# A change to a kernel

A Trainium2 kernel in raw Bass. Each change is traced through the code before it is run; then its result is given, and at the end why.

## The reference

~~~python
import numpy as np
import jax
import jax.numpy as jnp
def _softmax(x, axis=-1):
    return jax.nn.softmax(x, axis=axis)
def _gelu(x):
    return jax.nn.gelu(x, approximate=True)
def _silu(x):
    return jax.nn.silu(x)
def _sigmoid(x):
    return jax.nn.sigmoid(x)
def _layernorm(x, axis=-1, eps=1e-05):
    m = jnp.mean(x, axis=axis, keepdims=True)
    v = jnp.var(x, axis=axis, keepdims=True)
    return (x - m) / jnp.sqrt(v + eps)
def _scatter_add(tgt, idx, src, axis=0):
    return tgt.at[idx].add(src)
def _segment_sum(src, seg, n):
    return jax.ops.segment_sum(src, seg, n)
kernel_name = 'mk_adj_preln_d1_adj_r2_415518'
def setup_inputs(seed: int=0):
    np.random.seed(seed)
    _w = jnp.asarray
    def _rec_inputs():
        import jax
        import jax.numpy as jnp
        _gk = jax.random.key(seed)
        x = -0.0005207 + 1.001 * jax.random.normal(jax.random.fold_in(_gk, 1), (8192, 256), jnp.float32)
        _a = jax.random.bernoulli(jax.random.fold_in(_gk, 2), 0.000976562, (8192, 8192))
        _a = jnp.logical_or(_a, jnp.eye(8192, dtype=bool))
        _af = _a.astype(jnp.float32)
        _af = _af * jax.random.uniform(jax.random.fold_in(_gk, 3), (8192, 8192), jnp.float32, 0.05, 1)
        adj = _af
        return (x, adj)
    x, adj = _rec_inputs()
    def _L0_gnn_setup():
        import jax, jax.numpy as jnp
        import numpy as np
        N = 2048
        IN_F = 256
        OUT_F = 256
        key = jax.random.key(seed)
        k1, k2, k3, k4 = jax.random.split(key, 4)
        x = jax.random.normal(k1, (N, IN_F), dtype=jnp.float32)
        adj = jax.random.uniform(k2, (N, N), dtype=jnp.float32)
        bound = 1.0 / np.sqrt(IN_F)
        W = jax.random.uniform(k3, (OUT_F, IN_F), minval=-bound, maxval=bound, dtype=jnp.float32)
        b = jax.random.uniform(k4, (OUT_F,), minval=-bound, maxval=bound, dtype=jnp.float32)
        return {'x': x, 'adj': adj, 'W': W, 'b': b}
    _L0_gnn_all = _L0_gnn_setup()
    _L0_gnn_in = {k: v for k, v in _L0_gnn_all.items() if k in ('W', 'b')}
    del _L0_gnn_all
    return {'x': x, 'adj': adj, 'L0_gnn_W': _L0_gnn_in['W'], 'L0_gnn_b': _L0_gnn_in['b']}
def reference(x, adj, L0_gnn_W, L0_gnn_b):
    import jax
    import jax.numpy as jnp
    def _L0_gnn_ref(x, adj, W, b):
        import jax, jax.numpy as jnp
        import numpy as np
        N = 2048
        IN_F = 256
        OUT_F = 256
        adj_hat = adj + jnp.eye(adj.shape[0], dtype=adj.dtype)
        d = 1.0 / jnp.sqrt(adj_hat.sum(axis=1))
        norm_adj = d[:, None] * adj_hat * d[None, :]
        h = norm_adj @ x
        return h @ W.T + b
    h = jnp.maximum(_layernorm(x, axis=-1), 0.0)
    x = x + _L0_gnn_ref(h, adj, L0_gnn_W, L0_gnn_b)
    return x
_drawn_inputs = setup_inputs
def setup_inputs(seed=0):
    import zlib
    import numpy as np
    out = dict(_drawn_inputs(seed))
    spreads = {}
    factors = {}
    for name, (base, spread) in spreads.items():
        noise = np.random.default_rng([zlib.crc32(name.encode()), seed]).standard_normal(out[name].shape)
        drawn = base * np.exp(spread * noise) if base else spread * noise
        out[name] = jnp.asarray(drawn.astype(out[name].dtype))
    for name, factor in factors.items():
        out[name] = (out[name] * factor).astype(out[name].dtype)
    return out
~~~

## The kernel

This version passes the check below.

~~~python
from contextlib import ExitStack
import concourse.bass as bass
from concourse import mybir
P = 128
N = 8192
F = 256
R = 512
C = R // P
BLOCKS = N // R
GROUP = 4
GROUPS = BLOCKS // GROUP
BODY = 4
AHEAD = C * BODY
ROW_BODIES = BLOCKS // BODY
LN_EPS = 1e-5
GW = 2 * F + 2
SUMMED = F + 2
SUM4, MIX4, MUL4 = "NNNN", "TNTN", "TTTT"
PASS1_LOOPS = [[(SUM4, 2), (SUM4, 2)], [(MIX4, 1), (MIX4, 1), (SUM4, 2)],
               [(MIX4, 2), (MIX4, 2)], [(MIX4, 2), (MUL4, 2)]]
class Phase:
    def __init__(self, second, group, loops, bodies_before, t_before, rows_before, acc_before):
        self.second, self.group, self.loops = second, group, loops
        self.row0 = GROUP * group
        self.bodies = sum(n for _, n in loops)
        self.t_units = sum(kind.count("T") * n for kind, n in loops)
        self.n_units = sum(kind.count("N") * n for kind, n in loops)
        self.t_first = GROUP * group if second else 0
        self.n_first = GROUP * group
        self.bodies_before, self.t_before = bodies_before, t_before
        self.rows_before, self.acc_before = rows_before, acc_before
    def loop(self, k, row):
        found = []
        for j in (range(1) if k == 0 else range(1, len(self.loops))):
            before = self.loops[:j]
            found.append((*self.loops[j], self.bodies_before + self.bodies * row + sum(n for _, n in before),
                          sum(n * what.count("T") for what, n in before),
                          sum(n * what.count("N") for what, n in before)))
        return found
    def at(self, row):
        return self.row0 + row
def phases():
    found, bodies, t, rows, acc = [], 0, 0, 0, 0
    plans = [(False, g, PASS1_LOOPS[g]) for g in range(GROUPS)]
    plans += [(True, g, [(MUL4, 1), (MUL4, GROUPS - g - 1)][:GROUPS - g]) for g in range(GROUPS)]
    for second, g, loops in plans:
        ph = Phase(second, g, loops, bodies, t, rows, acc)
        found.append(ph)
        bodies += GROUP * ph.bodies
        t += GROUP * ph.t_units
        rows += GROUP
        acc += GROUP if ph.t_units else 0
    return found
def each_row(eng, plan, step):
    for ph, behind in zip(plan, [*plan[1:], None]):
        with eng.Fori(0, GROUP - 1) as row:
            step(ph, row, ph, row + 1)
        step(ph, GROUP - 1, behind, 0)
def gnn_kernel(nc, x_rows, adj_t, adj_n, w_t, bias, out_rows):
    f32, f32r = mybir.dt.float32, mybir.dt.float32r
    ALU, ACT, AX = mybir.AluOpType, mybir.ActivationFunctionType, mybir.AxisListType.X
    PHASES = phases()
    FIRST, SECOND = PHASES[:GROUPS], PHASES[GROUPS:]
    base_dram = nc.dram_tensor("base_dram", (BLOCKS, P, C, F), f32)
    ctx = ExitStack()
    with ctx:
        def sb(name, shape, dt=f32):
            return ctx.enter_context(nc.sbuf_tensor(name, shape, dt))
        def pb(name, shape):
            return ctx.enter_context(nc.psum_tensor(name, shape, f32))
        def sem(name):
            return ctx.enter_context(nc.semaphore(name))
        G = sb("G", [P, N // P, GW], f32r)
        raw = [sb(f"raw{s}", [P, C, R]) for s in range(BODY)]
        a_hi = sb("a_hi", [P, C, R], f32r)
        a_lo = sb("a_lo", [P, C, R], f32r)
        wt = sb("wt", [P, 2, F])
        bias_all = sb("bias_all", [P, F])
        ident = sb("ident", [P, P])
        zeros = sb("zeros", [P, P], f32r)
        minus_half = sb("minus_half", [P, C])
        x_in = sb("x_in", [P, C, F])
        x_bias = sb("x_bias", [P, C, F])
        h = sb("h", [P, C, F])
        h_t = sb("h_t", [P, 2, R])
        stats = sb("stats", [P, C, 6])
        meanvar = sb("meanvar", [P, C, 2])
        var_eps = sb("var_eps", [P, C])
        rstd = sb("rstd", [P, C])
        newton = sb("newton", [P, C])
        sums = sb("sums", [P, C, BLOCKS])
        total = sb("total", [P, C])
        d_row = sb("d_row", [P, C])
        d_all = sb("d_all", [P, N // P])
        part = sb("part", [P, C, SUMMED])
        g_all = sb("g_all", [P, C, F])
        base_in = x_in
        scaled = h
        result = g_all
        acc = pb("acc", [P, 2 * C, 512])
        tr_ps = acc[:, C:C + 2, :]
        g_ps = acc[:, C + 2:C + 4, :]
        raw_in = [sem(f"raw_in{s}") for s in range(BODY)]
        act_done = sem("act_done")
        dve_done = sem("dve_done")
        tile_used = sem("tile_used")
        const_in = sem("const_in")
        ident0 = sem("ident0")
        const_ready = sem("const_ready")
        x_here = sem("x_here")
        x_free = sem("x_free")
        stats_ready = sem("stats_ready")
        pool_step = sem("pool_step")
        h_ready = sem("h_ready")
        tr_ready = sem("tr_ready")
        ht_ready = sem("ht_ready")
        g_ready = sem("g_ready")
        g_used = sem("g_used")
        act_sums = sem("act_sums")
        sums_free = sem("sums_free")
        total_ready = sem("total_ready")
        d_ready = sem("d_ready")
        stats_step = sem("stats_step")
        g_added = sem("g_added")
        G_ready = sem("G_ready")
        base_ready = sem("base_ready")
        base_stored = sem("base_stored")
        base_here = sem("base_here")
        acc_free = sem("acc_free")
        scaled_ready = sem("scaled_ready")
        out_ready = sem("out_ready")
        out_stored = sem("out_stored")
        pool_gate = sem("pool_gate")
        dve_gate = sem("dve_gate")
        def gate(eng, signal):
            eng.sem_inc(signal, 1)
        block = ctx.enter_context(nc.Block())
        @block.sync
        def _(sp):
            sp.dma_start(wt[:, :, :], w_t).then_inc(const_in, 16)
            sp.dma_start(bias_all[:, :], bias[0:1, :].broadcast_to([P, F])).then_inc(const_in, 16)
            def load(ph, row, kind, body, t0, n0, i):
                t, n = t0 + i * kind.count("T"), n0 + i * kind.count("N")
                for s, what in enumerate(kind):
                    unit = BODY * body + s
                    sp.wait_ge(act_done, C * unit + C)
                    sp.wait_ge(dve_done, C * unit + C)
                    if what == "T":
                        src = adj_t[bass.ds(ph.at(row), 1), bass.ds(ph.t_first + t, 1), :, :, :]
                        t = t + 1
                    else:
                        src = adj_n[bass.ds(ph.at(row), 1), bass.ds(ph.n_first + n, 1), :, :, :]
                        n = n + 1
                    sp.dma_start(raw[s][:, :, :], src.rearrange("a b p c j -> (a b p) c j")).then_inc(raw_in[s], 16)
            for ph in PHASES:
                with sp.Fori(0, GROUP) as row:
                    if not ph.second:
                        sp.wait_ge(x_free, ph.at(row) + 1)
                        sp.dma_start(x_in[:, :, :], x_rows[bass.ds(ph.at(row), 1), :, :, :].rearrange(
                            "a p c f -> (a p) c f")).then_inc(x_here, 16)
                    for k in range(2):
                        for kind, count, body, t0, n0 in ph.loop(k, row):
                            with sp.Fori(0, count) as i:
                                load(ph, row, kind, body + i, t0, n0, i)
        @block.gpsimd
        def _(pool):
            pool.memset(ident[:, :], 0.0).then_inc(ident0, 1)
            pool.memset(minus_half[:, :], -0.5)
            pool.memset(zeros[:, :].bitcast(f32), 0.0)
            pool.memset(G[:, :, F:F + 2].bitcast(f32), 1.0)
            pool.wait_ge(ident0, 1)
            pool.affine_select(out=ident[:, :], in_=ident[:, :], compare_op=ALU.not_equal, fill=1.0, base=0,
                               pattern=[[-1, P]], channel_multiplier=1).then_inc(const_ready, 1)
            pool.wait_ge(const_ready, 1)
            pool.wait_ge(const_in, 32)
            NORM_STEPS, ROW_STEPS = 6, 10
            def rsqrt(step, out, v):
                step(pool.tensor_tensor(out, v, minus_half[:, :], ALU.pow))
                step(pool.tensor_tensor(newton[:, :], out, out, ALU.mult))
                step(pool.tensor_tensor(newton[:, :], newton[:, :], v, ALU.mult))
                step(pool.tensor_scalar(newton[:, :], newton[:, :], -0.5, 1.5, ALU.mult, ALU.add))
                return pool.tensor_tensor(out, out, newton[:, :], ALU.mult)
            bias_c = bias_all[:, :].rearrange("p (a f) -> p a f", a=1).broadcast_to([P, C, F])
            def normalise(at, step, first_one=False):
                pool.wait_ge(stats_ready, at + 1)
                gate(pool, pool_gate)
                step(pool.tensor_scalar(var_eps[:, :], meanvar[:, :, 1], LN_EPS, None, ALU.add))
                step(rsqrt(step, rstd[:, :], var_eps[:, :]))
                if not first_one:
                    pool.wait_ge(tr_ready, at)
                    gate(pool, pool_gate)
                for c in range(C):
                    last = pool.tensor_scalar(h[:, c, :], x_in[:, c, :], meanvar[:, c, 0:1], rstd[:, c:c + 1],
                                              ALU.subtract, ALU.mult)
                last.then_inc(h_ready, 1)
            def add_bias():
                pool.tensor_tensor(x_bias[:, :, :], x_in[:, :, :], bias_c, ALU.add).then_inc(x_free, 1)
            def first(ph, row, behind, row_behind):
                done = [0]
                at = ph.at(row)
                def step(ins):
                    done[0] += 1
                    ins.then_inc(pool_step, 1)
                    pool.wait_ge(pool_step, NORM_STEPS + at * ROW_STEPS + done[0])
                    gate(pool, pool_gate)
                pool.wait_ge(total_ready, at + 1)
                rsqrt(step, d_row[:, :], total[:, :]).then_inc(d_ready, 1)
                if not behind.second:
                    normalise(behind.at(row_behind), step)
                pool.wait_ge(base_ready, at + 1)
                gate(pool, pool_gate)
                pool.dma_start(base_dram[bass.ds(at, 1), :, :, :].rearrange("a p c f -> (a p) c f"),
                               x_bias[:, :, :]).then_inc(base_stored, 16)
                pool.wait_ge(base_stored, 16 * at + 16)
                if not behind.second:
                    add_bias()
                    assert done[0] == ROW_STEPS
            def second(ph, row, behind, row_behind):
                at = ph.at(row)
                pool.wait_ge(out_ready, at + 1)
                gate(pool, pool_gate)
                pool.dma_start(base_in[:, :, :], base_dram[bass.ds(at, 1), :, :, :].rearrange(
                    "a p c f -> (a p) c f")).then_inc(base_here, 16)
                pool.wait_ge(out_ready, at + 2)
                gate(pool, pool_gate)
                pool.dma_start(out_rows[bass.ds(at, 1), :, :, :].rearrange("a p c f -> (a p) c f"),
                               result[:, :, :]).then_inc(out_stored, 16)
                pool.wait_ge(out_stored, 16 * at + 16)
            at_start = [0]
            def start_step(ins):
                at_start[0] += 1
                ins.then_inc(pool_step, 1)
                pool.wait_ge(pool_step, at_start[0])
            normalise(0, start_step, True)
            add_bias()
            assert at_start[0] == NORM_STEPS
            each_row(pool, PHASES, lambda ph, *rest: (second if ph.second else first)(ph, *rest))
        @block.scalar
        def _(act):
            act.sem_inc(act_done, AHEAD)
            def units(ph, row, kind, body, t0, n0, i):
                t = ph.t_before + ph.t_units * row + t0 + i * kind.count("T")
                n = n0 + i * kind.count("N")
                for s, what in enumerate(kind):
                    act.wait_ge(raw_in[s], 16 * (body + 1))
                    if what == "T":
                        for b in range(C):
                            act.wait_ge(tile_used, C * t + b + 1)
                            nc.scalar.copy(a_hi[:, b, :], raw[s][:, b, :]).then_inc(act_done, 1)
                        t = t + 1
                    else:
                        for c in range(C // 2):
                            nc.scalar.activation(raw[s][:, c, :], raw[s][:, c, :], ACT.Copy,
                                                 accum_out=sums[:, c, bass.ds(n, 1)]).then_inc(act_done, 2)
                        n = n + 1
            def loops(ph, row, k):
                for kind, count, body, t0, n0 in ph.loop(k, row):
                    if k == 0 and not ph.second:
                        act.wait_ge(sums_free, ph.at(row) + 1)
                    with act.Fori(0, count) as i:
                        units(ph, row, kind, body + i, t0, n0, i)
            def step(ph, row, behind, row_behind):
                at = ph.at(row)
                loops(ph, row, 1)
                if not ph.second:
                    act.wait_ge(tr_ready, at + 1)
                    nc.scalar.activation(h_t[:, 0, :], tr_ps[:, 0, :], ACT.Relu)
                    nc.scalar.activation(h_t[:, 1, :], tr_ps[:, 1, :], ACT.Relu).then_inc(ht_ready, 1)
                if behind:
                    loops(behind, row_behind, 0)
                if ph.second:
                    act.wait_ge(tile_used, C * (ph.t_before + ph.t_units * (row + 1)) + C)
                    act.wait_ge(out_ready, at + 1)
                    for c in range(C):
                        nc.scalar.activation(scaled[:, c, :], acc[:, bass.ds(C * (row % 2) + c, 1), F:2 * F], ACT.Copy,
                                             scale=d_all[:, bass.ds(C * at + c, 1)]).then_inc(scaled_ready, 1)
            loops(PHASES[0], 0, 0)
            each_row(act, PHASES, step)
        @block.vector
        def _(dve):
            dve.sem_inc(dve_done, AHEAD)
            dve.sem_inc(acc_free, C)
            for buffer_free in (x_free, g_used, sums_free, out_ready):
                dve.sem_inc(buffer_free, 1)
            def units(ph, row, kind, body, t0, n0, i):
                n = n0 + i * kind.count("N")
                for s, what in enumerate(kind):
                    if what == "T":
                        for b in range(C):
                            dve.wait_ge(act_done, AHEAD + C * (BODY * body + s) + b + 1)
                            nc.vector.tensor_tensor(a_lo[:, b, :], raw[s][:, b, :], a_hi[:, b, :].bitcast(f32),
                                                    ALU.subtract).then_inc(dve_done, 1)
                    else:
                        dve.wait_ge(raw_in[s], 16 * (body + 1))
                        nc.vector.tensor_reduce(sums[:, C // 2:C, bass.ds(n, 1)], raw[s][:, C // 2:C, :], AX,
                                                ALU.add).then_inc(dve_done, C)
                        n = n + 1
            def loops(ph, row, k):
                for kind, count, body, t0, n0 in ph.loop(k, row):
                    with dve.Fori(0, count) as i:
                        units(ph, row, kind, body + i, t0, n0, i)
            def statistics(at):
                dve.wait_ge(x_here, 16 * at + 16)
                for c in range(C):
                    last = nc.vector.bn_stats(stats[:, c, :], x_in[:, c, :])
                last.then_inc(stats_step, 1)
                dve.wait_ge(stats_step, at + 1)
                gate(dve, dve_gate)
                for c in range(C):
                    last = nc.vector.bn_aggr(meanvar[:, c, :], stats[:, c, :])
                last.then_inc(stats_ready, 1)
            def row_sums(ph, row):
                row_done = AHEAD + C * BODY * (ph.bodies_before + ph.bodies * (row + 1))
                dve.wait_ge(act_done, row_done)
                dve.wait_ge(dve_done, row_done)
                nc.vector.tensor_reduce(total[:, :], sums[:, :, 0:ph.n_units], AX, ALU.add).then_inc(sums_free, 1)
                dve.wait_ge(sums_free, ph.at(row) + 2)
                if ph.t_units:
                    dve.wait_ge(tile_used, C * (ph.t_before + ph.t_units * (row + 1)) + C)
                    for c in range(C):
                        nc.vector.tensor_copy(part[:, c, :], acc[:, c, 0:SUMMED]).then_inc(acc_free, 1)
                    dve.wait_ge(acc_free, C * (ph.acc_before + row + 2))
                    nc.vector.scalar_tensor_tensor(out=total[:, :], in0=part[:, :, F], scalar=1.0, in1=total[:, :],
                                                   op0=ALU.add, op1=ALU.add).then_inc(total_ready, 1)
                else:
                    nc.vector.tensor_scalar(total[:, :], total[:, :], 1.0, None, ALU.add).then_inc(total_ready, 1)
            def finish_first(ph, row):
                at = ph.at(row)
                dve.wait_ge(d_ready, at + 1)
                nc.vector.tensor_copy(d_all[:, bass.ds(C * at, C)], d_row[:, :])
                dve.wait_ge(g_ready, at + 1)
                for c in range(C):
                    g_c = g_ps[:, c // 2, F * (c % 2):F * (c % 2) + F]
                    nc.vector.tensor_scalar(g_all[:, c, :], g_c, d_row[:, c:c + 1], None, ALU.mult)
                    last = nc.vector.tensor_scalar(G[:, bass.ds(C * at + c, 1), 0:F], g_c, d_row[:, c:c + 1], None, ALU.mult)
                last.then_inc(g_used, 1)
                dve.wait_ge(g_used, at + 2)
                nc.vector.tensor_tensor(G[:, bass.ds(C * at, C), F + 2:GW], g_all[:, :, :],
                                        G[:, bass.ds(C * at, C), 0:F].bitcast(f32), ALU.subtract).then_inc(G_ready, 1)
                if ph.t_units:
                    nc.vector.tensor_tensor(g_all[:, :, :], g_all[:, :, :], part[:, :, 0:F], ALU.add).then_inc(g_added, 1)
                    dve.wait_ge(g_added, ph.acc_before + row + 1)
                dve.wait_ge(x_free, at + 2)
                for c in range(C):
                    last = nc.vector.scalar_tensor_tensor(out=x_bias[:, c, :], in0=g_all[:, c, :],
                                                          scalar=d_row[:, c:c + 1], in1=x_bias[:, c, :],
                                                          op0=ALU.mult, op1=ALU.add)
                last.then_inc(base_ready, 1)
            def finish_second(ph, row):
                at = ph.at(row)
                dve.wait_ge(base_here, 16 * at + 16)
                for c in range(C):
                    dve.wait_ge(scaled_ready, C * at + c + 1)
                    nc.vector.scalar_tensor_tensor(out=scaled[:, c, :], in0=acc[:, bass.ds(C * (row % 2) + c, 1), 0:F],
                                                   scalar=d_all[:, bass.ds(C * at + c, 1)], in1=scaled[:, c, :],
                                                   op0=ALU.mult, op1=ALU.add).then_inc(acc_free, 1)
                dve.wait_ge(acc_free, C * (ph.acc_before + row + 2))
                nc.vector.tensor_tensor(result[:, :, :], scaled[:, :, :], base_in[:, :, :],
                                        ALU.add).then_inc(out_ready, 1)
            def step(ph, row, behind, row_behind):
                loops(ph, row, 1)
                if not ph.second:
                    row_sums(ph, row)
                    if not behind.second:
                        statistics(behind.at(row_behind))
                if behind:
                    loops(behind, row_behind, 0)
                (finish_second if ph.second else finish_first)(ph, row)
            statistics(0)
            loops(PHASES[0], 0, 0)
            each_row(dve, PHASES, step)
        @block.tensor
        def _(pe):
            pe.sem_inc(tile_used, C)
            pe.wait_ge(const_ready, 1)
            pe.wait_ge(const_in, 32)
            def mm(out, stationary, moving, start=False):
                return nc.tensor.matmul(out, stationary, moving, start=start, stop=False, skip_group_check=True)
            def open_banks(bank, freed):
                for c in range(C):
                    pe.wait_ge(acc_free, freed + c + 1)
                    mm(acc[:, bank + c, 0:2], zeros[:, :], zeros[:, 0:2], start=True)
            def products(ph, kind, bank, body, t):
                for s in [s for s, what in enumerate(kind) if what == "T"]:
                    for b in range(C):
                        Gb = G[:, bass.ds(C * (ph.t_first + t) + b, 1), :]
                        pe.wait_ge(dve_done, AHEAD + C * (BODY * body + s) + b + 1)
                        for c in range(C):
                            hi, lo = a_hi[:, b, P * c:P * c + P], a_lo[:, b, P * c:P * c + P]
                            if ph.second:
                                mm(acc[:, bank + c, 0:F], hi, Gb[:, :, 0:F])
                                mm(acc[:, bank + c, F:2 * F], hi, Gb[:, :, F + 2:GW])
                                last = mm(acc[:, bank + c, 0:F], lo, Gb[:, :, 0:F])
                            else:
                                mm(acc[:, c, 0:SUMMED], hi, Gb[:, :, 0:SUMMED])
                                mm(acc[:, c, 0:F], hi, Gb[:, :, F + 2:GW])
                                last = mm(acc[:, c, 0:SUMMED], lo, Gb[:, :, 0:SUMMED])
                        last.then_inc(tile_used, 1)
                    t = t + 1
            def loops(ph, row, k, bank):
                for kind, count, body, t0, n0 in ph.loop(k, row):
                    if "T" in kind:
                        with pe.Fori(0, count) as i:
                            products(ph, kind, bank, body + i, t0 + i * kind.count("T"))
            for ph in FIRST:
                if ph.group:
                    pe.wait_ge(G_ready, GROUP * ph.group - 1)
                with pe.Fori(0, GROUP) as row:
                    at = ph.at(row)
                    if ph.t_units:
                        open_banks(0, C * (ph.acc_before + row))
                    loops(ph, row, 0, 0)
                    pe.wait_ge(h_ready, at + 1)
                    for k in range(2):
                        for c in range(C):
                            last = nc.tensor.transpose(tr_ps[:, k, P * c:P * c + P], h[:, c, P * k:P * k + P], ident[:, :])
                    last.then_inc(tr_ready, 1)
                    if ph.group:
                        pe.wait_ge(G_ready, GROUP * ph.group)
                    loops(ph, row, 1, 0)
                    pe.wait_ge(ht_ready, at + 1)
                    pe.wait_ge(g_used, at + 1)
                    for c in range(C):
                        for k in range(2):
                            last = nc.tensor.matmul(g_ps[:, c // 2, F * (c % 2):F * (c % 2) + F],
                                                    h_t[:, k, P * c:P * c + P], wt[:, k, :],
                                                    start=(k == 0), stop=(k == 1))
                    last.then_inc(g_ready, 1)
            pe.wait_ge(acc_free, C * (SECOND[0].acc_before + 1))
            for ph in SECOND:
                with pe.Fori(0, GROUP // 2) as pair:
                    for side in range(2):
                        row = 2 * pair + side
                        open_banks(C * side, C * (ph.acc_before + row - 1))
                        loops(ph, row, 0, C * side)
                        pe.wait_ge(G_ready, BLOCKS)
                        loops(ph, row, 1, C * side)
def kernel(x, adj, L0_gnn_W, L0_gnn_b):
    import numpy as np
    import concourse.bacc as bacc
    from concourse.bass_utils import run_bass_kernel_spmd
    x, adj = np.asarray(x), np.asarray(adj)
    W, b = np.asarray(L0_gnn_W), np.asarray(L0_gnn_b)
    x_rows = np.ascontiguousarray(x.reshape(BLOCKS, C, P, F).transpose(0, 2, 1, 3))
    adj_t = np.ascontiguousarray(adj.reshape(BLOCKS, R, BLOCKS, C, P).transpose(0, 2, 4, 3, 1))
    adj_n = np.ascontiguousarray(adj.reshape(BLOCKS, C, P, BLOCKS, R).transpose(0, 3, 2, 1, 4))
    w_t = np.ascontiguousarray(W.T.reshape(2, P, F).transpose(1, 0, 2))
    bias = np.ascontiguousarray(b.reshape(1, F))
    given = {"x_rows": x_rows, "adj_t": adj_t, "adj_n": adj_n, "w_t": w_t, "bias": bias}
    nc = bacc.Bacc("TRN2", target_bir_lowering=False, num_devices=1)
    args = [nc.dram_tensor(name, a.shape, mybir.dt.from_np(a.dtype), kind="ExternalInput").ap()
            for name, a in given.items()]
    out = nc.dram_tensor("out_rows", x_rows.shape, mybir.dt.float32, kind="ExternalOutput").ap()
    gnn_kernel(nc, *args, out)
    r = run_bass_kernel_spmd(nc, [given], core_ids=[0])
    got = r.results[0]["out_rows"]
    return np.ascontiguousarray(got.transpose(0, 2, 1, 3).reshape(N, F))
~~~

## The check

Each version is built for the chip and then run in the instruction-level simulator with its race detector on. The run must end, and the outputs must be finite and agree with the reference within bounds. A version can fail by a data race, a semaphore race, a deadlock, NaN or inf, wrong values, a read of memory that it has not written, or a refusal by the build. The simulator fills memory that was never written with NaN and refuses most reads of bytes that still belong to an earlier tile.

## Change 1, to the kernel above

~~~diff
--- before.py
+++ after.py
@@ -13,8 +13,8 @@
 AHEAD = C * BODY
 ROW_BODIES = BLOCKS // BODY
 LN_EPS = 1e-5
-GW = 2 * F + 2
 SUMMED = F + 2
+GW = 2 * SUMMED
 SUM4, MIX4, MUL4 = "NNNN", "TNTN", "TTTT"
 PASS1_LOOPS = [[(SUM4, 2), (SUM4, 2)], [(MIX4, 1), (MIX4, 1), (SUM4, 2)],
                [(MIX4, 2), (MIX4, 2)], [(MIX4, 2), (MUL4, 2)]]
@@ -80,7 +80,7 @@
         zeros = sb("zeros", [P, P], f32r)
         minus_half = sb("minus_half", [P, C])
         x_in = sb("x_in", [P, C, F])
-        x_bias = sb("x_bias", [P, C, F])
+        base_out = sb("base_out", [P, C, F])
         h = sb("h", [P, C, F])
         h_t = sb("h_t", [P, 2, R])
         stats = sb("stats", [P, C, 6])
@@ -95,6 +95,8 @@
         part = sb("part", [P, C, SUMMED])
         g_all = sb("g_all", [P, C, F])
         base_in = x_in
+        x_again = base_out
+        base = part[:, :, 0:F]
         scaled = h
         result = g_all
         acc = pb("acc", [P, 2 * C, 512])
@@ -108,7 +110,6 @@
         ident0 = sem("ident0")
         const_ready = sem("const_ready")
         x_here = sem("x_here")
-        x_free = sem("x_free")
         stats_ready = sem("stats_ready")
         pool_step = sem("pool_step")
         h_ready = sem("h_ready")
@@ -121,11 +122,14 @@
         total_ready = sem("total_ready")
         d_ready = sem("d_ready")
         stats_step = sem("stats_step")
-        g_added = sem("g_added")
         G_ready = sem("G_ready")
         base_ready = sem("base_ready")
         base_stored = sem("base_stored")
+        base_step = sem("base_step")
+        x_here_again = sem("x_here_again")
         base_here = sem("base_here")
+        g_scaled = sem("g_scaled")
+        full_base = sem("full_base")
         acc_free = sem("acc_free")
         scaled_ready = sem("scaled_ready")
         out_ready = sem("out_ready")
@@ -155,7 +159,7 @@
             for ph in PHASES:
                 with sp.Fori(0, GROUP) as row:
                     if not ph.second:
-                        sp.wait_ge(x_free, ph.at(row) + 1)
+                        sp.wait_ge(h_ready, ph.at(row) + 1)
                         sp.dma_start(x_in[:, :, :], x_rows[bass.ds(ph.at(row), 1), :, :, :].rearrange(
                             "a p c f -> (a p) c f")).then_inc(x_here, 16)
                     for k in range(2):
@@ -193,8 +197,6 @@
                     last = pool.tensor_scalar(h[:, c, :], x_in[:, c, :], meanvar[:, c, 0:1], rstd[:, c:c + 1],
                                               ALU.subtract, ALU.mult)
                 last.then_inc(h_ready, 1)
-            def add_bias():
-                pool.tensor_tensor(x_bias[:, :, :], x_in[:, :, :], bias_c, ALU.add).then_inc(x_free, 1)
             def first(ph, row, behind, row_behind):
                 done = [0]
                 at = ph.at(row)
@@ -207,20 +209,35 @@
                 rsqrt(step, d_row[:, :], total[:, :]).then_inc(d_ready, 1)
                 if not behind.second:
                     normalise(behind.at(row_behind), step)
+                    assert done[0] == ROW_STEPS
+                pool.wait_ge(g_scaled, at + 1)
+                gate(pool, pool_gate)
+                if ph.t_units:
+                    last = pool.tensor_tensor(base_out[:, :, :], g_all[:, :, :], part[:, :, 0:F], ALU.add)
+                else:
+                    last = pool.tensor_copy(base_out[:, :, :], g_all[:, :, :])
+                last.then_inc(base_ready, 1)
                 pool.wait_ge(base_ready, at + 1)
                 gate(pool, pool_gate)
                 pool.dma_start(base_dram[bass.ds(at, 1), :, :, :].rearrange("a p c f -> (a p) c f"),
-                               x_bias[:, :, :]).then_inc(base_stored, 16)
+                               base_out[:, :, :]).then_inc(base_stored, 16)
                 pool.wait_ge(base_stored, 16 * at + 16)
-                if not behind.second:
-                    add_bias()
-                    assert done[0] == ROW_STEPS
             def second(ph, row, behind, row_behind):
                 at = ph.at(row)
-                pool.wait_ge(out_ready, at + 1)
-                gate(pool, pool_gate)
                 pool.dma_start(base_in[:, :, :], base_dram[bass.ds(at, 1), :, :, :].rearrange(
                     "a p c f -> (a p) c f")).then_inc(base_here, 16)
+                pool.dma_start(x_again[:, :, :], x_rows[bass.ds(at, 1), :, :, :].rearrange(
+                    "a p c f -> (a p) c f")).then_inc(x_here_again, 16)
+                pool.wait_ge(base_here, 16 * at + 16)
+                gate(pool, pool_gate)
+                d_wide = d_all[:, bass.ds(C * at, C)].rearrange("p (c a) -> p c a", a=1).broadcast_to([P, C, F])
+                pool.tensor_tensor(base_in[:, :, :], base_in[:, :, :], d_wide, ALU.mult).then_inc(base_step, 1)
+                pool.wait_ge(x_here_again, 16 * at + 16)
+                pool.tensor_tensor(x_again[:, :, :], x_again[:, :, :], bias_c, ALU.add).then_inc(base_step, 1)
+                pool.wait_ge(base_step, 2 * at + 2)
+                pool.wait_ge(out_ready, at + 1)
+                pool.tensor_tensor(base, base_in[:, :, :], x_again[:, :, :], ALU.add).then_inc(full_base, 1)
+                pool.wait_ge(full_base, at + 1)
                 pool.wait_ge(out_ready, at + 2)
                 gate(pool, pool_gate)
                 pool.dma_start(out_rows[bass.ds(at, 1), :, :, :].rearrange("a p c f -> (a p) c f"),
@@ -232,7 +249,6 @@
                 ins.then_inc(pool_step, 1)
                 pool.wait_ge(pool_step, at_start[0])
             normalise(0, start_step, True)
-            add_bias()
             assert at_start[0] == NORM_STEPS
             each_row(pool, PHASES, lambda ph, *rest: (second if ph.second else first)(ph, *rest))
         @block.scalar
@@ -268,6 +284,13 @@
                     nc.scalar.activation(h_t[:, 1, :], tr_ps[:, 1, :], ACT.Relu).then_inc(ht_ready, 1)
                 if behind:
                     loops(behind, row_behind, 0)
+                if not ph.second:
+                    act.wait_ge(d_ready, at + 1)
+                    act.wait_ge(g_ready, at + 1)
+                    for c in range(C):
+                        last = nc.scalar.activation(g_all[:, c, :], g_ps[:, c // 2, F * (c % 2):F * (c % 2) + F], ACT.Copy,
+                                                    scale=d_row[:, c:c + 1])
+                    last.then_inc(g_scaled, 1)
                 if ph.second:
                     act.wait_ge(tile_used, C * (ph.t_before + ph.t_units * (row + 1)) + C)
                     act.wait_ge(out_ready, at + 1)
@@ -280,7 +303,7 @@
         def _(dve):
             dve.sem_inc(dve_done, AHEAD)
             dve.sem_inc(acc_free, C)
-            for buffer_free in (x_free, g_used, sums_free, out_ready):
+            for buffer_free in (h_ready, g_used, sums_free, out_ready):
                 dve.sem_inc(buffer_free, 1)
             def units(ph, row, kind, body, t0, n0, i):
                 n = n0 + i * kind.count("N")
@@ -316,6 +339,7 @@
                 nc.vector.tensor_reduce(total[:, :], sums[:, :, 0:ph.n_units], AX, ALU.add).then_inc(sums_free, 1)
                 dve.wait_ge(sums_free, ph.at(row) + 2)
                 if ph.t_units:
+                    dve.wait_ge(base_ready, ph.at(row))
                     dve.wait_ge(tile_used, C * (ph.t_before + ph.t_units * (row + 1)) + C)
                     for c in range(C):
                         nc.vector.tensor_copy(part[:, c, :], acc[:, c, 0:SUMMED]).then_inc(acc_free, 1)
@@ -328,34 +352,21 @@
                 at = ph.at(row)
                 dve.wait_ge(d_ready, at + 1)
                 nc.vector.tensor_copy(d_all[:, bass.ds(C * at, C)], d_row[:, :])
-                dve.wait_ge(g_ready, at + 1)
-                for c in range(C):
-                    g_c = g_ps[:, c // 2, F * (c % 2):F * (c % 2) + F]
-                    nc.vector.tensor_scalar(g_all[:, c, :], g_c, d_row[:, c:c + 1], None, ALU.mult)
-                    last = nc.vector.tensor_scalar(G[:, bass.ds(C * at + c, 1), 0:F], g_c, d_row[:, c:c + 1], None, ALU.mult)
-                last.then_inc(g_used, 1)
+                dve.wait_ge(g_scaled, at + 1)
+                nc.vector.tensor_copy(G[:, bass.ds(C * at, C), 0:F], g_all[:, :, :]).then_inc(g_used, 1)
                 dve.wait_ge(g_used, at + 2)
-                nc.vector.tensor_tensor(G[:, bass.ds(C * at, C), F + 2:GW], g_all[:, :, :],
+                nc.vector.tensor_tensor(G[:, bass.ds(C * at, C), SUMMED:SUMMED + F], g_all[:, :, :],
                                         G[:, bass.ds(C * at, C), 0:F].bitcast(f32), ALU.subtract).then_inc(G_ready, 1)
-                if ph.t_units:
-                    nc.vector.tensor_tensor(g_all[:, :, :], g_all[:, :, :], part[:, :, 0:F], ALU.add).then_inc(g_added, 1)
-                    dve.wait_ge(g_added, ph.acc_before + row + 1)
-                dve.wait_ge(x_free, at + 2)
-                for c in range(C):
-                    last = nc.vector.scalar_tensor_tensor(out=x_bias[:, c, :], in0=g_all[:, c, :],
-                                                          scalar=d_row[:, c:c + 1], in1=x_bias[:, c, :],
-                                                          op0=ALU.mult, op1=ALU.add)
-                last.then_inc(base_ready, 1)
             def finish_second(ph, row):
                 at = ph.at(row)
-                dve.wait_ge(base_here, 16 * at + 16)
+                dve.wait_ge(full_base, at + 1)
                 for c in range(C):
                     dve.wait_ge(scaled_ready, C * at + c + 1)
                     nc.vector.scalar_tensor_tensor(out=scaled[:, c, :], in0=acc[:, bass.ds(C * (row % 2) + c, 1), 0:F],
                                                    scalar=d_all[:, bass.ds(C * at + c, 1)], in1=scaled[:, c, :],
                                                    op0=ALU.mult, op1=ALU.add).then_inc(acc_free, 1)
                 dve.wait_ge(acc_free, C * (ph.acc_before + row + 2))
-                nc.vector.tensor_tensor(result[:, :, :], scaled[:, :, :], base_in[:, :, :],
+                nc.vector.tensor_tensor(result[:, :, :], scaled[:, :, :], base,
                                         ALU.add).then_inc(out_ready, 1)
             def step(ph, row, behind, row_behind):
                 loops(ph, row, 1)
@@ -384,16 +395,16 @@
                 for s in [s for s, what in enumerate(kind) if what == "T"]:
                     for b in range(C):
                         Gb = G[:, bass.ds(C * (ph.t_first + t) + b, 1), :]
+                        both = Gb.rearrange("p a (two w) -> p (a two) w", two=2)[:, :, 0:F]
                         pe.wait_ge(dve_done, AHEAD + C * (BODY * body + s) + b + 1)
                         for c in range(C):
                             hi, lo = a_hi[:, b, P * c:P * c + P], a_lo[:, b, P * c:P * c + P]
                             if ph.second:
-                                mm(acc[:, bank + c, 0:F], hi, Gb[:, :, 0:F])
-                                mm(acc[:, bank + c, F:2 * F], hi, Gb[:, :, F + 2:GW])
+                                mm(acc[:, bank + c, :], hi, both)
                                 last = mm(acc[:, bank + c, 0:F], lo, Gb[:, :, 0:F])
                             else:
                                 mm(acc[:, c, 0:SUMMED], hi, Gb[:, :, 0:SUMMED])
-                                mm(acc[:, c, 0:F], hi, Gb[:, :, F + 2:GW])
+                                mm(acc[:, c, 0:F], hi, Gb[:, :, SUMMED:SUMMED + F])
                                 last = mm(acc[:, c, 0:SUMMED], lo, Gb[:, :, 0:SUMMED])
                         last.then_inc(tile_used, 1)
                     t = t + 1
@@ -410,7 +421,7 @@
                     if ph.t_units:
                         open_banks(0, C * (ph.acc_before + row))
                     loops(ph, row, 0, 0)
-                    pe.wait_ge(h_ready, at + 1)
+                    pe.wait_ge(h_ready, at + 2)
                     for k in range(2):
                         for c in range(C):
                             last = nc.tensor.transpose(tr_ps[:, k, P * c:P * c + P], h[:, c, P * k:P * k + P], ident[:, :])
~~~

### Trace

1. Hunks in diff order.
 - `GW = 2 * SUMMED`: 514 becomes 516, so `G` grows.
 - `x_bias` becomes `base_out`, 4096 bytes per partition. New aliases are `x_again = base_out` and `base = part[:, :, 0:F]`.
 - Semaphores: `x_free` and `g_added` go. `base_step`, `x_here_again`, `g_scaled` and `full_base` come.
 - SP waits on `h_ready` before loading `x_in`.
 - Pool: `add_bias` goes. `first` forms `base_out` and stores it. `second` reloads base and x, multiplies by `d_all`, adds bias, and writes `base`.
 - ACT: scales `g_ps` (banks 6, 7) into `g_all`.
 - DVE: seeds `h_ready` instead of `x_free`, adds `wait_ge(base_ready, ph.at(row))`, copies `g_all` into `G`, and drops the base arithmetic. `finish_second` uses `full_base` and `base`.
 - PE: one 512-column matmul over `both`; transposes wait for `h_ready, at + 2`.

2. Space. `G` is 64*516*4 = 132096. The four `raw` are 32768 (164864), `a_hi` and `a_lo` 16384 (181248), `wt` 2048, `bias_all` 1024, `ident` and `zeros` 1024 (185344), and `minus_half` 16. Then `x_in`, `base_out`, `h` and `h_t` add 16384 (201744). The small ones are 96+32+48+256+32+256 = 720 (202464). `part` adds 4128 and `g_all` 4096, giving 210688. The Trainium skill's SBUF page puts the usable size at about 208 KiB, so about 2,100 bytes remain. Rounding about ten small tensors up to 32 bytes costs well under that.

3. Layout of `G`. Columns 0:256 are high, 256:258 ones, 258:514 low. Columns 514:516 are never written. Does `both` read them? The rearrange splits 516 into two rows of 258 and takes 0:F, so it reads 0..255 and 258..513. First-pass reads 0:258 and 258:514 stay inside the written part as well.

4. The wide matmul. `mm(acc[:, bank + c, :], hi, both)` has 2*256 = 512 moving columns and 512 fp32 outputs, exactly one 2 KiB bank. The PSUM page permits 512 columns per matmul. `open_banks` clears the whole bank's bits with `start=True` on columns 0:2 and puts zeros there, so the first wide product adds to zero there and overwrites elsewhere. The low product then adds on 0:F. Columns 0:F hold hi*Ghi + lo*Ghi and F:2F hold hi*Glo, as before. The moving AP has step 258 in its middle dimension and unit step inside, with partitions from dim 0. Legal.

5. `h_ready` counts. DVE seeds 1. SP at row 0 waits 1; can Pool's increment meet that wait? `normalise(0)` needs `stats_ready`, which needs `x_here`, which needs that SP load, so only the seed can. After `normalise(at)` the value is at+2. PE waits at+2 for row at, correct. SP for row 1 waits 2, for row 15 waits 16, each meaning the previous row was normalised. `normalise` is now the last reader of `x_in` in that row, and `bn_stats` precedes it through `stats_ready`. `meanvar` is also safe: `statistics(at+1)` waits for the x load, which follows `normalise(at)`.

6. Does the new SP wait close a cycle? SP at the start of row at+1 needs `normalise(at)`, done in Pool's `first(at-1)`. That needs `total_ready` of row at-1, statistics of row at, transposes of row at-1, and Pool's finished `first(at-2)`. The last needs ACT's `g_scaled` for row at-2, which comes after `loops` of row at-1. All those loads are already issued. No cycle.

7. ACT's new block. Row 0: `loops(0,1)`, relus, loop 0 of row 1, then `d_ready` 1 and `g_ready` 1. `g_ready` needs `ht_ready`, signalled earlier on ACT, and `d_ready` needs `total_ready` from DVE's `row_sums`. For row 4 (group 1), PE waits `G_ready` 3 before loop 0 and 4 after the transposes. `G_ready` 4 needs row 3's `g_scaled`, which follows ACT's loop 0 of row 4, which of PE's work in row 4 needs only loop 0. Row 15: loop 0 of the second pass uses blocks 0..3 and precedes PE's `wait_ge(G_ready, BLOCKS)`. Everything proceeds.

8. `g_all` as a written buffer. ACT at row at must follow three readers from row at-1. Pool's base op: `d_ready` at+1 is signalled in Pool's `first(at)`, after `base_ready` and `base_stored` were waited in `first(at-1)`. DVE's copy: `g_used` gates PE's `g_ready`. DVE's subtract comes after `g_used`, so is it covered? `d_ready` at+1 follows `total_ready` at+1, whose DVE instruction is later than the subtract on a queue the skill calls strict FIFO. More than that, `row_sums` waits `dve_done` for loops issued after `finish_first(at-1)`. A completed later DVE instruction closes it.

9. `g_ps` banks. ACT reads 6 and 7; PE rewrites them only after `g_used, at + 1`, which DVE signals after `g_scaled`. In pass two, row 1 opens banks 4..7 only after row 0's `wait_ge(G_ready, BLOCKS)`, and `G_ready` 16 follows `g_scaled` 16. DVE's `part` copies read banks 0..3. No bank is shared at one time.

10. `d_row`. Pool rewrites it in `first(at+1)`, after `wait_ge(g_scaled, at + 1)` in `first(at)`, hence after ACT's read. DVE's `d_all` copy precedes `total_ready` at+2.

11. `part`. In row 4 DVE waits `base_ready` 4, all earlier rows; at row 15 it waits 15. So Pool's read for the previous row is done before the overwrite. Could the wait hang? `base_ready` 15 needs `g_scaled` 15, at the end of ACT's step 14, before ACT's `loops(15,1)` that `row_sums(15)` awaits anyway. Pool's read of row 4's `part` follows `total_ready` 5, which DVE gives after the copies are waited on through `acc_free`.

12. `base_out`. Pool writes row at after `base_stored` 16*at. The DMA waits `base_ready, at + 1`. In group 0 the `tensor_copy` branch is taken and `part` is not read unwritten.

13. Pool's `second(0)` now loads without first waiting `out_ready`. Target `x_in`: `normalise(15)` finished before `h_ready` 17, then PE, `g_ready` 16, `g_scaled` 16, Pool. Source `base_dram`: `base_stored` 256 was waited at row 15, so all rows have landed. Target `base_out`: the same wait freed it. For at=7, both targets were last read by the op whose `full_base` 7 was waited. Each DMA has its own semaphore and one transfer in flight.

14. `d_wide`. It reads `d_all[4*at : 4*at+4]`. At row 0, DVE may still be near its row-15 copy, which writes columns 60:64; bytes 0:4 are disjoint and ordered by the later `total_ready` signals. At row 15 the previous `out_ready` follows the row-15 copy. The broadcast [P, 4, 256] has step 0 inside, only as an input. Both Pool operands lie in SBUF, so GpSimd's PSUM ban is not touched.

15. `base` and `result`. `base_step` reaches 2 at row 0 and 32 at row 15 and is waited before the add, so neither in-place op is read early. Writing `base` waits `out_ready, at + 1`, the end of DVE's read of row at-1. DVE's write of `result` waits `full_base, at + 1`, which Pool gives after `out_stored` of row at-1. Row 0 writing `g_all` follows Pool's last read of it in `first(15)`. No cycle: Pool asks `out_ready` at+2 only after giving `full_base`.

16. Values. Stored base is d*g + part; the second pass forms d*(that) + x + bias and adds d*acc. This equals the old sum. Step count: 4+1+4+1 = 10, so the moved assert holds for rows with a first-pass successor. No fault was found. The riskiest new access is ACT's overwrite of `g_all`, closed by `act.wait_ge(d_ready, at + 1)`. The remaining doubt is the builder's treatment of the 512-wide split operand and the unprinted allocator padding. The forecast is a pass.

Verdict before the run: it passes the check (chance of passing: 84 in 100).

### Result

The version passed the check.

## Why change 1 passed

A near version failed with a data race:

~~~text
RaceCondition: Single-core race (core 0)
WRITE(part) without proper synchronization with prior op READ(part) which is Pool instruction #104, but this WRITE is only synchronized with Pool instructions through #103.
Prior Instruction I-1604 :  PL TensorTensor out=[dt.float32@base_out_set:[[1024, 128], [1, 1024]]] in=[dt.float32@g_all_set:[[1024, 128], [1, 1024]], dt.float32@part_set:[[1032, 128], [258, 4], [1, 256]]] op=AluOpType.add  update:S[base_ready]++1
Current Instruction I-5618 : DVE TensorCopy wait:S[tile_used]>=R[DVE_tmp_5615] out=[dt.float32@part_set:[[1032, 128], [1, 258]]] in=[dt.float32@acc_set:[[4096, 128], [1, 258]]]  update:S[acc_free]++1
~~~

From that version to this one:

~~~diff
--- before.py
+++ after.py
@@ -340,4 +340,5 @@
                 dve.wait_ge(sums_free, ph.at(row) + 2)
                 if ph.t_units:
+                    dve.wait_ge(base_ready, ph.at(row))
                     dve.wait_ge(tile_used, C * (ph.t_before + ph.t_units * (row + 1)) + C)
                     for c in range(C):
~~~

The place most easily broken is `part`. Change 1 moves the addition of `part` from DVE to Pool: `pool.tensor_tensor(base_out[:, :, :], g_all[:, :, :], part[:, :, 0:F], ALU.add)`. In the kernel above, DVE both wrote `part` and read it, and `dve.wait_ge(g_added, ph.acc_before + row + 1)` waited for that read before the next row's copies. The change deletes that pair, so a reader on another engine needs a new wait.

The line that supplies it is `dve.wait_ge(base_ready, ph.at(row))`. Pool's instruction that writes `base_out` increments `base_ready` once per row (in group 0 it is a `tensor_copy` that does not read `part`), so at row `at` the value `at` means that it has finished for rows 0 to at-1, and with it Pool's reads of `part` for those rows.

The near version lacks only this line. Its message names the pair: Pool I-1604, the `TensorTensor` reading `part` with `update:S[base_ready]++1`, and DVE I-5618, the `TensorCopy` writing `part`, whose printed wait is on `tile_used`. DVE was synchronized with Pool only through #103, while the read is #104. `total_ready` does not help, since it is signalled after the copies.

The deciding rule comes from the message and the code: a write must be ordered after an earlier read by another engine. The Trainium skill's overview agrees that engines are unsynchronized.

On a chip. No chip run of this version is shown, and a pass in the simulator leaves that open.

The trace in hindsight. The forecast was right. Step 11 decided it: it quotes the `base_ready` wait and counts 4 at row 4 and 15 at row 15, both correct.

Step 8 is right that "`row_sums` waits `dve_done` for loops issued after `finish_first(at-1)`": `step` runs `loops(ph, row, 1)` after the previous row's `finish_first`. Its claim that "A completed later DVE instruction" closes the matter rests on queue order; no explicit wait on `G_ready` is printed on ACT or DVE there. The pass settles this for the simulator only.

Step 14 misnames a range: at row 0 `d_wide` reads columns 0:4 of `d_all`, which are 16 bytes per partition and not "bytes 0:4"; they are still disjoint from columns 60:64. The allocator-padding doubt and the split-operand doubt in step 16 are settled for this build.

To carry over. When a buffer's last reader moves to another engine and the old same-engine wait is deleted, check that the next writer is ordered after the new reader's read for the previous row, as `dve.wait_ge(base_ready, ph.at(row))` does here.
